# A change to a kernel

A Trainium2 kernel in raw Bass. Each change is traced through the code before it is run; then its result is given, and at the end why.

## The kernel

This version passes the check below. Parts that the changes do not touch are left out, as marked.

~~~python
from contextlib import ExitStack
import concourse.bass as bass
from concourse import mybir
F32 = mybir.dt.float32
F32R = mybir.dt.float32r
BF16 = mybir.dt.bfloat16
I32 = mybir.dt.int32
ALU = mybir.AluOpType
ACT = mybir.ActivationFunctionType
AX = mybir.AxisListType
P = 128
MASKED = -9e15
SLOPE = 0.2
EPS = 1e-5
def resnorm_gat_kernel(nc, x, x_t, adj_t, w1, a_src1, a_dst1, b1, w2, a_src2, a_dst2, b2, w3, a3, out):
    B, N, D = x.shape
    H, F = a_src1.shape
    HF = H * F
# ... lines 19 to 22 left out
    C2 = D + 4
    C2P = C2 // 2
# ... lines 25 to 27 left out
    with ExitStack() as ctx:
        def sb(name, shape, dt=F32):
            return ctx.enter_context(nc.sbuf_tensor(name, shape, dt))
        def sem(name):
            return ctx.enter_context(nc.semaphore(name))
        ident = sb("ident", [P, P])
# ... lines 34 to 45 left out
        mask0, mask1 = sb("mask0", [P, 2, N], BF16), sb("mask1", [P, 2, N], BF16)
        mask_t = sb("mask_t", [P, N], BF16)
        att1, att2, att3 = sb("att1", [P, 2 * H]), sb("att2", [P, 2]), sb("att3", [P, 2])
        xl = sb("xl", [P, C1])
        xl_hi, xl_lo = sb("xl_hi", [P, HF], F32R), sb("xl_lo", [P, HF], F32R)
        z1, e1, p1 = sb("z1", [P, H, N]), sb("e1", [P, H, N]), sb("p1", [P, H, N])
# ... lines 52 to 59 stand in the diff
        top2, ntop2, nmax2 = sb("top2", [P, 1]), sb("ntop2", [P, 1]), sb("nmax2", [P, 1])
# ... lines 61 to 66 stand in the diff
        top3, ntop3, nmax3 = sb("top3", [P, 1]), sb("ntop3", [P, 1]), sb("nmax3", [P, 1])
        den3, rden3 = sb("den3", [P, 1]), sb("rden3", [P, 1])
        relu3, x1_relu3, y3 = sb("relu3", [P, D]), sb("x1_relu3", [P, D]), sb("y3", [P, D])
        res = sb("res", [P, 2, D])
        ln2, ln3 = sb("ln2", [P, 16]), sb("ln3", [P, 16])
        wide = ctx.enter_context(nc.psum_tensor("wide", [P, 3, 512], F32))
        pair = ctx.enter_context(nc.psum_tensor("pair", [P, 2, 512], F32))
        heads = ctx.enter_context(nc.psum_tensor("heads", [P, 2, 512], F32))
        score = ctx.enter_context(nc.psum_tensor("score", [P, 512], F32))
        vectors_in, bias_in = sem("vectors_in"), sem("bias_in")
# ... lines 77 to 79 left out
        raw_pads, product_used, raw_att, w_hi_made, w_lo_made = sem("raw_pads"), sem("product_used"), sem("raw_att"), sem("w_hi_made"), sem("w_lo_made")
        (xt_hi_s, xt_lo_s, x_b2_s, mask_t_s, mask0_s, mask1_s) = map(
            sem, ("xt_hi_s", "xt_lo_s", "x_b2_s", "mask_t_s", "mask0_s", "mask1_s"))
        (xw1_s, bcast1_s, pt1_s, av1_s, ht_s) = map(sem, ("xw1_s", "bcast1_s", "pt1_s", "av1_s", "ht_s"))
        (hw2_s, bcast2_s, pt2_s, av2_s, x1t_s) = map(sem, ("hw2_s", "bcast2_s", "pt2_s", "av2_s", "x1t_s"))
        (xw3_s, bcast3_s, av3_s) = map(sem, ("xw3_s", "bcast3_s", "av3_s"))
# ... lines 86 to 92 stand in the diff
        (y2_s, bn2_s, mv2_s, ve2_s, lnv2_s, guess2_s, step2_s, factor2_s, rstd2_s, x1_s, x1_hi_s, x1_lo_s) = map(
            sem, ("y2_s", "bn2_s", "mv2_s", "ve2_s", "lnv2_s", "guess2_s", "step2_s", "factor2_s", "rstd2_s",
                  "x1_s", "x1_hi_s", "x1_lo_s"))
        (att3_s, wh_hi_s, wh_lo_s, top3_s, ntop3_s, nmax3_s, z3_s, e3_s, p3_s, rden3_s, p3_hi_s, p3_lo_s) = map(
            sem, ("att3_s", "wh_hi_s", "wh_lo_s", "top3_s", "ntop3_s", "nmax3_s", "z3_s", "e3_s", "p3_s",
                  "rden3_s", "p3_hi_s", "p3_lo_s"))
        (relu3_s, x1_relu3_s, y3_s, bn3_s, mv3_s, ve3_s, lnv3_s, guess3_s, step3_s, factor3_s, rstd3_s, res_s) = map(
            sem, ("relu3_s", "x1_relu3_s", "y3_s", "bn3_s", "mv3_s", "ve3_s", "lnv3_s", "guess3_s", "step3_s",
                  "factor3_s", "rstd3_s", "res_s"))
        def live(g):
            return not isinstance(g, int) or 0 <= g < B
        def wait(eng, s, g, per=1, short=0):
            if not isinstance(g, int) or g >= 0:
                eng.wait_ge(s, g * per + (per - short))
# ... lines 107 to 117 left out
        def weight_tiles():
            for kt in range(KT1):
                yield "w1", kt, C1, w1_hi[:, kt, :], w1_lo[:, kt, :], w1
            for kt in range(KT2):
                yield "w2", kt, C2, w2_hi[:, kt, :], w2_lo[:, kt, :], w2
# ... lines 123 to 129 stand in the diff
        def _(sp):
            def rows(v, n):
                return v.unsqueeze(0).broadcast_to([P, n])
            sp.dma_start(a_src1_rows[:, :], rows(a_src1.rearrange("h f -> (h f)"), HF)).then_inc(vectors_in, 16)
            sp.dma_start(a_dst1_rows[:, :], rows(a_dst1.rearrange("h f -> (h f)"), HF)).then_inc(vectors_in, 16)
# ... lines 135 to 176 left out
        def _(pe):
            pe.wait_ge(consts_made, 1)
            def split_matmul(dst, k, kts, lhs, rhs, last=None):
                n = 0
                for a, b in ((0, 0), (0, 1), (1, 0)):
                    for ch, d in enumerate(dst):
                        mm = pe.matmul(d, lhs[a], rhs[b](ch), start=(k == 0 and n == 0),
# ... lines 184 to 186 left out
            def xw1(g, c, kts):
                if not live(g):
                    return
                if kts[0] == 0:
                    if isinstance(g, int) and g == 0:
                        pe.wait_ge(w_hi_made, KT1)
# ... lines 193 to 200 stand in the diff
                        (xt_hi[:, c, k * P:(k + 1) * P], xt_lo[:, c, k * P:(k + 1) * P]),
                        (lambda ch: w1_hi[:, k, ch * C1P:(ch + 1) * C1P],
                         lambda ch: w1_lo[:, k, ch * C1P:(ch + 1) * C1P]))
                if kts[-1] == KT1 - 1:
                    mm.then_inc(xw1_s, 1)
            def hw2(g, kts):
                if not live(g):
                    return
                if kts[0] == 0:
                    if isinstance(g, int) and g == 0:
# ... lines 211 to 217 stand in the diff
                        wait(pe, ht_hi_s, g, 2, half)
                        wait(pe, ht_lo_s, g, 2, half)
                    mm = split_matmul(
                        [pair[:, ch, 0:C2P] for ch in range(2)], k, KT2,
                        (ht_hi[:, k * P:(k + 1) * P], ht_lo[:, k * P:(k + 1) * P]),
                        (lambda ch: w2_hi[:, k, ch * C2P:(ch + 1) * C2P],
                         lambda ch: w2_lo[:, k, ch * C2P:(ch + 1) * C2P]))
                if kts[-1] == KT2 - 1:
                    mm.then_inc(hw2_s, 1)
            def xw3(g, kts):
                if not live(g):
                    return
                if kts[0] == 0:
                    if isinstance(g, int) and g == 0:
                        pe.wait_ge(w_hi_made, TILES)
                        pe.wait_ge(w_lo_made, TILES)
                    wait(pe, x1_hi_s, g)
                    wait(pe, x1_lo_s, g)
                    if not isinstance(g, int) or g + 2 < B:
                        wait(pe, xl_s, g + 2)
                for k in kts:
                    mm = split_matmul(
                        [wide[:, ch, 0:C2P] for ch in range(2)], k, KT3,
                        (x1_hi[:, k * P:(k + 1) * P], x1_lo[:, k * P:(k + 1) * P]),
                        (lambda ch: w3_hi[:, k, ch * C2P:(ch + 1) * C2P],
                         lambda ch: w3_lo[:, k, ch * C2P:(ch + 1) * C2P]))
                if kts[-1] == KT3 - 1:
                    mm.then_inc(xw3_s, 1)
            def spread(dst, col, mask, n, done):
                for k in range(n):
                    pe.matmul(dst[:, k * N:(k + 1) * N], col[:, k:k + 1].broadcast_to([P, P]), ident[:, :],
                              is_transpose=True, start=(k == 0), stop=False, skip_group_check=True)
                pe.matmul(dst[:, 0:n * N].rearrange("p (k s) -> p k s", k=n), ident_b[:, :],
                          mask.unsqueeze(1).broadcast_to([P, n, N]), start=False, stop=True,
                          skip_group_check=True).then_inc(done, 1)
            def bcast1(g, c):
# ... lines 254 to 267 stand in the diff
                    wait(pe, mask1_s, g)
# ... lines 269 to 282 stand in the diff
                    wait(pe, p1_lo_s, g)
                    wait(pe, xl_hi_s, g)
                    wait(pe, xl_lo_s, g)
                    for k in range(H):
                        dst = heads[:, k // 2, (k % 2) * F:(k % 2 + 1) * F]
                        cols = slice(k * F, (k + 1) * F)
                        for n, (a, b) in enumerate(((p1_hi, xl_hi), (p1_hi, xl_lo), (p1_lo, xl_hi))):
                            mm = pe.matmul(dst, a[:, k, :], b[:, cols], start=(n == 0), stop=(n == 2),
                                           skip_group_check=True)
# ... lines 292 to 302 left out
            def av_wide(dst, p_hi, p_lo, v_hi, v_lo, done):
                for n, (a, b) in enumerate(((p_hi, v_hi), (p_hi, v_lo), (p_lo, v_hi))):
                    mm = pe.matmul(dst, a[:, :], b[:, 0:D], start=(n == 0), stop=(n == 2))
                mm.then_inc(done, 1)
            def av2(g):
                if live(g):
                    wait(pe, p2_hi_s, g)
                    wait(pe, p2_lo_s, g)
# ... lines 311 to 323 stand in the diff
                if live(g):
                    wait(pe, p3_hi_s, g)
                    wait(pe, p3_lo_s, g)
                    wait(pe, wh_hi_s, g)
                    wait(pe, wh_lo_s, g)
# ... lines 329 to 369 stand in the diff
                    wait(act, nmax3_s, g)
                    wait(act, p3_lo_s, g - 1)
                    wait(act, rden3_s, g - 1)
                    act.activation(p3[:, :], e3[:, :], ACT.Exp, bias=nmax3[:, 0:1],
                                   accum_out=den3[:, 0:1]).then_inc(p3_s, 1)
                    wait(act, rden3_s, g)
                    wait(act, av3_s, g - 1)
                    act.activation(p3_hi[:, :], p3[:, :], ACT.Copy, scale=rden3[:, 0:1]).then_inc(p3_hi_s, 1)
            def x1_halves(g):
# ... lines 379 to 392 stand in the diff
                    wait(act, xw1_s, g - 2)
                    act.activation(xt_hi[:, c, :], xt[:, c, :], ACT.Copy).then_inc(xt_hi_s, 1)
            def root_guess(g, ln, ve_s, lnv_s, guess_s):
                if live(g):
                    wait(act, ve_s, g)
                    act.activation(ln[:, 9:10], ln[:, 8:9], ACT.Ln).then_inc(lnv_s, 1)
                    wait(act, lnv_s, g)
                    act.activation(ln[:, 10:11], ln[:, 9:10], ACT.Exp, scale=-0.5).then_inc(guess_s, 1)
            def relu_part3(g):
                if live(g):
                    wait(act, av3_s, g)
                    wait(act, x1_relu3_s, g - 1)
                    act.activation(relu3[:, :], pair[:, 0, :], ACT.Relu, scale=1.0 - SLOPE).then_inc(relu3_s, 1)
            def xl_halves(g):
                if live(g):
# ... lines 408 to 418 stand in the diff
                                       accum_out=den1[:, k:k + 1]).then_inc(p1_s, 1)
            def p1_halves(g):
                if live(g):
                    wait(act, pt1_s, g)
# ... lines 423 to 434 stand in the diff
                    wait(act, nmax2_s, g)
                    wait(act, pt2_s, g - 1)
                    wait(act, rden2_s, g - 1)
                    act.activation(p2[:, :], e2[:, :], ACT.Exp, bias=nmax2[:, 0:1],
                                   accum_out=den2[:, 0:1]).then_inc(p2_s, 1)
            def p2_halves(g):
# ... lines 441 to 477 stand in the diff
            dve.wait_ge(vectors_in, 5 * 16)
            dve.memset(b1_rows[:, HF:C1], 0.0).then_inc(raw_pads, 1)
            product = 0
            for t, (name, kt, cols, _hi, _lo, _src) in enumerate(weight_tiles()):
# ... lines 482 to 496 left out
                for j, (vec, at, n) in enumerate(vecs):
# ... lines 498 to 500 left out
                    scratch = ex[:, j * n % HF:j * n % HF + n]
                    dve.tensor_tensor_reduce(scratch, raw[:, at:at + n], vec, 1.0, 0.0, ALU.mult, ALU.add,
                                             raw[:, base + j:base + j + 1]).then_inc(product_used, 1)
                dve.wait_ge(product_used, product)
# ... lines 505 to 521 stand in the diff
            def make_mask1(g, c):
                if live(g):
                    wait(dve, bcast3_s, g - 2)
                    mask_of(mask1[:, c, :], g, c, mask1_s)
# ... lines 526 to 528 left out
                    mask_of(mask_t[:, :], g, c, mask_t_s)
            def att_wh(g):
# ... lines 531 to 602 stand in the diff
                                             op0=ALU.mult, op1=ALU.subtract).then_inc(p3_lo_s, 1)
            def x1_rest(g):
# ... lines 605 to 669 stand in the diff
                    wait(dve, av1_s, g - 1, 2)
# ... lines 671 to 715 stand in the diff
        def _(pool):
            pool.memset(ident[:, :], 0.0).then_inc(ident_zero, 1)
            pool.wait_ge(ident_zero, 1)
            pool.affine_select(out=ident[:, :], in_=ident[:, :], compare_op=ALU.not_equal, fill=1.0, base=0,
# ... lines 720 to 744 left out
            def xl_rest(g):
                if live(g):
                    wait(pool, xl_hi_s, g)
                    wait(pool, av1_s, g - 1, 2)
                    pool.tensor_tensor(xl_lo[:, :], xl[:, 0:HF], xl_hi[:, :], ALU.subtract).then_inc(xl_lo_s, 1)
            def xt_rest(g, c):
                if live(g):
# ... lines 752 to 765 stand in the diff
           L0_gnn_att_dst2, L0_gnn_b2, L1_gnn_W, L1_gnn_a):
    import numpy as np
# ... lines 768 to 770 left out
    B, N, D = x.shape
# ... lines 772 to 789 left out
~~~

## The check

Each version is built for the chip and then run in the instruction-level simulator with its race detector on. The run must end, and the outputs must be finite and agree with the reference within bounds. A version can fail by a data race, a semaphore race, a deadlock, NaN or inf, wrong values, a read of memory that it has not written, or a refusal by the build. The simulator fills memory that was never written with NaN and refuses most reads of bytes that still belong to an earlier tile.

## Change 1, to the kernel above

~~~diff
--- before.py
+++ after.py
@@ -52,8 +52,10 @@
         p1_hi, p1_lo = sb("p1_hi", [P, H, N], F32R), sb("p1_lo", [P, H, N], F32R)
         top1, ntop1, nmax1 = sb("top1", [P, H]), sb("ntop1", [P, H]), sb("nmax1", [P, H])
         den1, rden1 = sb("den1", [P, H]), sb("rden1", [P, H])
-        ex, exm, h = sb("ex", [P, HF]), sb("exm", [P, HF]), sb("h", [P, HF])
+        p1_n = sb("p1_n", [P, H, N])
+        neg, ex, h = sb("neg", [P, HF]), sb("ex", [P, HF]), sb("h", [P, HF])
         ht_hi, ht_lo = sb("ht_hi", [P, HF], F32R), sb("ht_lo", [P, HF], F32R)
+        x2 = sb("x2", [P, C2])
         x2_hi, x2_lo = sb("x2_hi", [P, C2], F32R), sb("x2_lo", [P, C2], F32R)
         z2, e2, p2 = sb("z2", [P, N]), sb("e2", [P, N]), sb("p2", [P, N])
         p2_hi, p2_lo = sb("p2_hi", [P, N], F32R), sb("p2_lo", [P, N], F32R)
@@ -61,6 +63,7 @@
         den2, rden2 = sb("den2", [P, 1]), sb("rden2", [P, 1])
         y2, x1 = sb("y2", [P, D]), sb("x1", [P, 2, D])
         x1_hi, x1_lo = sb("x1_hi", [P, D], F32R), sb("x1_lo", [P, D], F32R)
+        wh = sb("wh", [P, C2])
         wh_hi, wh_lo = sb("wh_hi", [P, C2], F32R), sb("wh_lo", [P, C2], F32R)
         z3, e3, p3 = sb("z3", [P, N]), sb("e3", [P, N]), sb("p3", [P, N])
         p3_hi, p3_lo = sb("p3_hi", [P, N], F32R), sb("p3_lo", [P, N], F32R)
@@ -86,7 +89,8 @@
         (att1_s, xl_s, xl_hi_s, xl_lo_s) = map(sem, ("att1_s", "xl_s", "xl_hi_s", "xl_lo_s"))
         (top1_s, ntop1_s, nmax1_s, z1_s, e1_s, p1_s, rden1_s, p1_hi_s, p1_lo_s) = map(
             sem, ("top1_s", "ntop1_s", "nmax1_s", "z1_s", "e1_s", "p1_s", "rden1_s", "p1_hi_s", "p1_lo_s"))
-        (ex_s, exm_s, h_s, ht_hi_s, ht_lo_s) = map(sem, ("ex_s", "exm_s", "h_s", "ht_hi_s", "ht_lo_s"))
+        (p1_n_s, neg_s, ex_s, h_s, ht_hi_s, ht_lo_s) = map(sem, ("p1_n_s", "neg_s", "ex_s", "h_s", "ht_hi_s", "ht_lo_s"))
+        x2_s, wh_s = sem("x2_s"), sem("wh_s")
         (att2_s, x2_hi_s, x2_lo_s, top2_s, ntop2_s, nmax2_s, z2_s, e2_s, p2_s, rden2_s, p2_hi_s, p2_lo_s) = map(
             sem, ("att2_s", "x2_hi_s", "x2_lo_s", "top2_s", "ntop2_s", "nmax2_s", "z2_s", "e2_s", "p2_s",
                   "rden2_s", "p2_hi_s", "p2_lo_s"))
@@ -123,7 +127,7 @@
             for kt in range(KT3):
                 yield "w3", kt, C2, w3_hi[:, kt, :], w3_lo[:, kt, :], w3
         TILES = KT1 + KT2 + KT3
-        a_src1_rows, a_dst1_rows = h, exm
+        a_src1_rows, a_dst1_rows = h, neg
         a2_rows, a3_rows = res, x1
         block = ctx.enter_context(nc.Block())
         @block.sync
@@ -193,8 +197,8 @@
                         pe.wait_ge(w_lo_made, KT1)
                     wait(pe, xt_hi_s, g)
                     wait(pe, xt_lo_s, g)
-                    wait(pe, wh_hi_s, g - 3)
-                    wait(pe, wh_lo_s, g - 3)
+                    wait(pe, wh_s, g - 3)
+                    wait(pe, p2_lo_s, g - 2)
                 for k in kts:
                     mm = split_matmul(
                         [wide[:, ch, 0:C1P] for ch in range(3)], k, KT1,
@@ -211,7 +215,8 @@
                         pe.wait_ge(w_hi_made, KT1 + KT2)
                         pe.wait_ge(w_lo_made, KT1 + KT2)
                     wait(pe, y3_s, g - 2)
-                    wait(pe, x1_lo_s, g - 1)
+                    wait(pe, z3_s, g - 2)
+                    wait(pe, top3_s, g - 2)
                 for k in kts:
                     if k in (0, KT2 // 2):
                         half = 1 if k == 0 else 0
@@ -254,14 +259,13 @@
                 if live(g):
                     wait(pe, att1_s, g)
                     wait(pe, mask0_s, g)
-                    wait(pe, p2_lo_s, g - 2)
+                    wait(pe, p1_lo_s, g - 1)
                     spread(score, att1, mask0[:, c, :], H, bcast1_s)
             def bcast2(g, c):
                 if live(g):
                     wait(pe, att2_s, g)
-                    if not isinstance(g, int) or g + 1 < B:
-                        wait(pe, p1_lo_s, g + 1)
-                    spread(score, att2, mask0[:, c, :], 1, bcast2_s)
+                    wait(pe, x1_lo_s, g - 1)
+                    spread(wide[:, 2, :], att2, mask0[:, c, :], 1, bcast2_s)
             def bcast3(g, c):
                 if live(g):
                     wait(pe, att3_s, g)
@@ -269,14 +273,14 @@
                     spread(pair[:, 1, :], att3, mask1[:, c, :], 1, bcast3_s)
             def pt1(g):
                 if live(g):
-                    wait(pe, p1_s, g, H)
+                    wait(pe, p1_n_s, g)
                     for k in range(H):
-                        mm = pe.transpose(score[:, k * N:(k + 1) * N], p1[:, k, :], ident[:, :])
+                        mm = pe.transpose(score[:, k * N:(k + 1) * N], p1_n[:, k, :], ident[:, :])
                     mm.then_inc(pt1_s, 1)
             def pt2(g):
                 if live(g):
                     wait(pe, p2_s, g)
-                    pe.transpose(score[:, 0:N], p2[:, :], ident[:, :]).then_inc(pt2_s, 1)
+                    pe.transpose(wide[:, 2, 0:N], p2[:, :], ident[:, :]).then_inc(pt2_s, 1)
             def av1(g):
                 if live(g):
                     wait(pe, p1_hi_s, g)
@@ -311,13 +315,13 @@
                     wait(pe, x2_hi_s, g)
                     wait(pe, x2_lo_s, g)
                     av_wide(pair[:, 0, :], p2_hi, p2_lo, x2_hi, x2_lo, av2_s)
-            def x1t(g):
+            def x1t(g, c):
                 if live(g):
                     wait(pe, x1_s, g)
-                    wait(pe, z3_s, g - 1)
-                    wait(pe, top3_s, g - 1)
+                    if not isinstance(g, int) or g + 2 < B:
+                        wait(pe, xl_s, g + 2)
                     for k in range(KT3):
-                        mm = pe.transpose(pair[:, 1, k * P:(k + 1) * P], x1[:, c2(g), k * P:(k + 1) * P],
+                        mm = pe.transpose(wide[:, 2, k * P:(k + 1) * P], x1[:, c, k * P:(k + 1) * P],
                                           ident[:, :])
                     mm.then_inc(x1t_s, 1)
             def av3(g):
@@ -329,41 +333,45 @@
                     if not isinstance(g, int) or g + 1 < B:
                         wait(pe, y2_s, g + 1)
                     av_wide(pair[:, 0, :], p3_hi, p3_lo, wh_hi, wh_lo, av3_s)
-            parity = [0]
-            def c2(g):
-                return parity[0]
             def step(i, c):
-                parity[0] = c
                 xw1(i, c, [0])
                 bcast3(i - 3, 1 - c)
                 xw1(i, c, [1, 2])
-                x1t(i - 2)
                 ht(i - 1)
+                xw1(i, c, [3])
                 av3(i - 3)
-                xw1(i, c, [3])
                 hw2(i - 1, [0, 1])
                 bcast1(i, c)
-                hw2(i - 1, [2, 3, 4, 5, 6, 7])
+                hw2(i - 1, [2, 3, 4, 5])
+                x1t(i - 2, c)
+                hw2(i - 1, [6, 7])
+                xw3(i - 2, [0])
                 pt1(i)
-                xw3(i - 2, [0, 1])
                 bcast2(i - 1, 1 - c)
+                xw3(i - 2, [1, 2])
                 av1(i)
-                xw3(i - 2, [2])
                 pt2(i - 1)
                 xw3(i - 2, [3])
                 av2(i - 1)
             run(pe, step)
         @block.scalar
         def _(act):
+            act.preload_act_table_set("natural_log_exp_and_others")
             for t, (_n, kt, cols, hi, _lo, _src) in enumerate(weight_tiles()):
                 act.wait_ge(raw_att, t + 1)
                 act.activation(hi, w_raw[:, t % 2, 0:cols], ACT.Copy).then_inc(w_hi_made, 1)
+            def wh_copy(g):
+                if live(g):
+                    wait(act, att3_s, g)
+                    wait(act, wh_lo_s, g - 1)
+                    wait(act, wh_hi_s, g - 1)
+                    act.activation(wh[:, :].rearrange("p (a b) -> p a b", a=2), wide[:, 0:2, 0:C2P],
+                                   ACT.Copy).then_inc(wh_s, 1)
             def wh_halves(g):
                 if live(g):
-                    wait(act, att3_s, g)
+                    wait(act, wh_s, g)
                     wait(act, av3_s, g - 1)
-                    act.activation(wh_hi[:, :].rearrange("p (a b) -> p a b", a=2), wide[:, 0:2, 0:C2P],
-                                   ACT.Copy).then_inc(wh_hi_s, 1)
+                    act.activation(wh_hi[:, :], wh[:, :], ACT.Copy).then_inc(wh_hi_s, 1)
             def exp3(g):
                 if live(g):
                     wait(act, e3_s, g)
@@ -379,14 +387,14 @@
                 if live(g):
                     wait(act, x1t_s, g)
                     wait(act, xw3_s, g - 1)
-                    act.activation(x1_hi[:, :], pair[:, 1, :], ACT.Copy).then_inc(x1_hi_s, 1)
+                    act.activation(x1_hi[:, :], wide[:, 2, :], ACT.Copy).then_inc(x1_hi_s, 1)
             def ht_halves(g):
                 if live(g):
                     for half in range(2):
                         wait(act, ht_s, g, 2, 1 - half)
                         wait(act, hw2_s, g - 1)
                         act.activation(ht_hi[:, half * 512:(half + 1) * 512], heads[:, half, :],
-                                       ACT.Copy).then_inc(ht_hi_s, 1)
+                                       ACT.Copy, bias=-1.0).then_inc(ht_hi_s, 1)
             def xt_halves(g, c):
                 if live(g):
                     wait_dma(act, xt_in, g, c)
@@ -408,11 +416,19 @@
                     wait(act, xl_s, g)
                     wait(act, av1_s, g - 1, 2)
                     act.activation(xl_hi[:, :], xl[:, 0:HF], ACT.Copy).then_inc(xl_hi_s, 1)
+            def project1(g):
+                if live(g):
+                    wait(act, top1_s, g)
+                    wait(act, e1_s, g - 1)
+                    for k in range(H):
+                        last = act.activation(z1[:, k, :], score[:, k * N:(k + 1) * N], ACT.Identity,
+                                              bias=att1[:, H + k:H + k + 1])
+                    last.then_inc(z1_s, 1)
             def exp1(g):
                 if live(g):
                     wait(act, e1_s, g)
                     wait(act, nmax1_s, g)
-                    wait(act, pt1_s, g - 1)
+                    wait(act, p1_n_s, g - 1)
                     wait(act, rden1_s, g - 1)
                     for k in range(H):
                         act.activation(p1[:, k, :], e1[:, k, :], ACT.Exp, bias=nmax1[:, k:k + 1],
@@ -423,12 +439,18 @@
                     wait(act, av1_s, g - 1, 2)
                     act.activation(p1_hi[:, :, :].rearrange("p a b -> p (a b)"), score[:, :],
                                    ACT.Copy).then_inc(p1_hi_s, 1)
+            def x2_copy(g):
+                if live(g):
+                    wait(act, att2_s, g)
+                    wait(act, x2_lo_s, g - 1)
+                    wait(act, x2_hi_s, g - 1)
+                    act.activation(x2[:, :].rearrange("p (a b) -> p a b", a=2), pair[:, :, 0:C2P],
+                                   ACT.Copy).then_inc(x2_s, 1)
             def x2_halves(g):
                 if live(g):
-                    wait(act, att2_s, g)
+                    wait(act, x2_s, g)
                     wait(act, av2_s, g - 1)
-                    act.activation(x2_hi[:, :].rearrange("p (a b) -> p a b", a=2), pair[:, :, 0:C2P],
-                                   ACT.Copy).then_inc(x2_hi_s, 1)
+                    act.activation(x2_hi[:, :], x2[:, :], ACT.Copy).then_inc(x2_hi_s, 1)
             def exp2(g):
                 if live(g):
                     wait(act, e2_s, g)
@@ -441,37 +463,40 @@
                 if live(g):
                     wait(act, pt2_s, g)
                     wait(act, av2_s, g - 1)
-                    act.activation(p2_hi[:, :], score[:, 0:N], ACT.Copy).then_inc(p2_hi_s, 1)
-            def elu_exp(g, banks):
-                if live(g):
-                    wait(act, rden1_s, g)
-                    wait(act, exm_s, g - 1, 2)
-                    for b in banks:
-                        wait(act, av1_s, g, 2, 1 - b)
-                        for k in (2 * b, 2 * b + 1):
-                            last = act.activation(ex[:, k * F:(k + 1) * F],
-                                                  heads[:, b, (k % 2) * F:(k % 2 + 1) * F],
-                                                  ACT.Exp, scale=rden1[:, k:k + 1])
-                        last.then_inc(ex_s, 1)
+                    act.activation(p2_hi[:, :], wide[:, 2, 0:N], ACT.Copy).then_inc(p2_hi_s, 1)
+            def elu_negative(g, b):
+                if live(g):
+                    if isinstance(g, int) and g == 0 and b == 0:
+                        act.wait_ge(raw_att, TILES)
+                    wait(act, av1_s, g, 2, 1 - b)
+                    wait(act, ex_s, g - 1, 2)
+                    cols = slice(b * 512, (b + 1) * 512)
+                    act.activation(neg[:, cols], heads[:, b, :], ACT.Relu, scale=-1.0).then_inc(neg_s, 1)
+                    wait(act, neg_s, g, 2, 1 - b)
+                    wait(act, h_s, g - 1, 2)
+                    act.activation(ex[:, cols], neg[:, cols], ACT.Exp, scale=-1.0).then_inc(ex_s, 1)
             def step(i, c):
                 if isinstance(i, int) and i == 0:
                     xt_halves(0, 0)
+                wh_copy(i - 3)
+                root_guess(i - 2, ln2, ve2_s, lnv2_s, guess2_s)
                 wh_halves(i - 3)
-                root_guess(i - 2, ln2, ve2_s, lnv2_s, guess2_s)
                 exp3(i - 3)
-                x1_halves(i - 2)
                 ht_halves(i - 1)
                 relu_part3(i - 3)
                 xl_halves(i)
+                project1(i)
                 root_guess(i - 3, ln3, ve3_s, lnv3_s, guess3_s)
                 exp1(i)
+                x1_halves(i - 2)
+                x2_copy(i - 1)
+                p1_halves(i)
                 xt_halves(i + 1, 1 - c)
                 x2_halves(i - 1)
-                p1_halves(i)
                 exp2(i - 1)
-                elu_exp(i, [0])
+                elu_negative(i, 0)
                 p2_halves(i - 1)
-                elu_exp(i, [1])
+                elu_negative(i, 1)
             run(act, step)
         @block.vector
         def _(dve):
@@ -505,17 +530,31 @@
                 dve.sem_inc(raw_att, 1)
                 dve.wait_ge(raw_att, t + 1)
             dve.wait_ge(bias_in, 2 * 16)
-            def top_of(dst, src, bc_s, top_s, g, n):
-                wait(dve, bc_s, g)
-                dve.tensor_reduce(dst[:, 0:n], src, AX.X, ALU.max).then_inc(top_s, 1)
-            def negative_max(g, top, dst_col, ntop, nmax, top_s, ntop_s, nmax_s, p_s, per):
-                wait(dve, top_s, g)
-                dve.scalar_tensor_tensor(out=ntop[:, :], in0=top[:, :], scalar=-1.0, in1=dst_col,
-                                         op0=ALU.mult, op1=ALU.subtract).then_inc(ntop_s, 1)
-                wait(dve, ntop_s, g)
-                wait(dve, p_s, g - 1, per)
-                dve.scalar_tensor_tensor(out=nmax[:, :], in0=ntop[:, :], scalar=SLOPE, in1=ntop[:, :],
-                                         op0=ALU.mult, op1=ALU.min).then_inc(nmax_s, 1)
+            def top_of(g, dst, src, bc_s, top_s):
+                if live(g):
+                    wait(dve, bc_s, g)
+                    dve.tensor_reduce(dst, src, AX.X, ALU.max).then_inc(top_s, 1)
+            def negative_top(g, top, dst_col, ntop, top_s, ntop_s):
+                if live(g):
+                    wait(dve, top_s, g)
+                    dve.scalar_tensor_tensor(out=ntop[:, :], in0=top[:, :], scalar=-1.0, in1=dst_col,
+                                             op0=ALU.mult, op1=ALU.subtract).then_inc(ntop_s, 1)
+            def negative_max(g, ntop, nmax, ntop_s, nmax_s, p_s, per):
+                if live(g):
+                    wait(dve, ntop_s, g)
+                    wait(dve, p_s, g - 1, per)
+                    dve.scalar_tensor_tensor(out=nmax[:, :], in0=ntop[:, :], scalar=SLOPE, in1=ntop[:, :],
+                                             op0=ALU.mult, op1=ALU.min).then_inc(nmax_s, 1)
+            def project(g, z, src, dst_col, e_s, z_s):
+                if live(g):
+                    wait(dve, e_s, g - 1)
+                    dve.tensor_scalar(z[:, :], src, dst_col, None, ALU.add).then_inc(z_s, 1)
+            def leaky(g, z, e, z_s, e_s, p_s, per):
+                if live(g):
+                    wait(dve, z_s, g)
+                    wait(dve, p_s, g - 1, per)
+                    dve.scalar_tensor_tensor(out=e, in0=z, scalar=SLOPE, in1=z,
+                                             op0=ALU.mult, op1=ALU.max).then_inc(e_s, 1)
             def mask_of(dst, g, c, done):
                 wait_dma(dve, adj_in, g, c)
                 dve.tensor_scalar(dst, adj[:, c, :], 0.0, MASKED, ALU.is_le, ALU.mult).then_inc(done, 1)
@@ -531,72 +570,59 @@
                 if live(g):
                     wait(dve, xw3_s, g)
                     dve.tensor_copy(att3[:, :], wide[:, 1, S2:S2 + 2]).then_inc(att3_s, 1)
-            def wh_rest(g):
-                if live(g):
-                    wait(dve, wh_hi_s, g)
-                    wait(dve, av3_s, g - 1)
-                    dve.tensor_tensor(wh_lo[:, :].rearrange("p (a b) -> p a b", a=2), wide[:, 0:2, 0:C2P],
-                                      wh_hi[:, :].rearrange("p (a b) -> p a b", a=2),
-                                      ALU.subtract).then_inc(wh_lo_s, 1)
-            def elu(g):
-                if live(g):
-                    for b in range(2):
-                        wait(dve, ex_s, g, 2, 1 - b)
-                        wait(dve, h_s, g - 1, 2)
-                        dve.tensor_scalar(exm[:, b * 512:(b + 1) * 512], ex[:, b * 512:(b + 1) * 512], 1.0, -1.0,
-                                          ALU.min, ALU.add).then_inc(exm_s, 1)
-                        wait(dve, exm_s, g, 2, 1 - b)
-                        wait(dve, ht_s, g - 1, 2)
-                        for k in (2 * b, 2 * b + 1):
-                            last = dve.scalar_tensor_tensor(
-                                out=h[:, k * F:(k + 1) * F], in0=heads[:, b, (k % 2) * F:(k % 2 + 1) * F],
-                                scalar=rden1[:, k:k + 1], in1=exm[:, k * F:(k + 1) * F],
-                                op0=ALU.mult, op1=ALU.max)
-                        last.then_inc(h_s, 1)
-            def scores3(g):
-                if live(g):
-                    top_of(top3, pair[:, 1, 0:N], bcast3_s, top3_s, g, 1)
-                    negative_max(g, top3, att3[:, 1:2], ntop3, nmax3, top3_s, ntop3_s, nmax3_s, p3_s, 1)
-                    dve.tensor_scalar(z3[:, :], pair[:, 1, 0:N], att3[:, 1:2], None, ALU.add).then_inc(z3_s, 1)
-                    wait(dve, z3_s, g)
-                    wait(dve, p3_s, g - 1)
-                    dve.scalar_tensor_tensor(out=e3[:, :], in0=z3[:, :], scalar=SLOPE, in1=z3[:, :],
-                                             op0=ALU.mult, op1=ALU.max).then_inc(e3_s, 1)
+            def elu(g, b):
+                if live(g):
+                    wait(dve, ex_s, g, 2, 1 - b)
+                    wait(dve, ht_s, g - 1, 2)
+                    cols = slice(b * 512, (b + 1) * 512)
+                    dve.scalar_tensor_tensor(out=h[:, cols], in0=heads[:, b, :], scalar=0.0, in1=ex[:, cols],
+                                             op0=ALU.max, op1=ALU.add).then_inc(h_s, 1)
             def residual2(g, c):
                 if live(g):
                     wait(dve, av2_s, g)
                     wait(dve, x_b2_s, g)
                     dve.scalar_tensor_tensor(out=y2[:, :], in0=pair[:, 0, :], scalar=rden2[:, 0:1],
                                              in1=x_b2[:, c, :], op0=ALU.mult, op1=ALU.add).then_inc(y2_s, 1)
-                    moments(g, ln2, y2, y2_s, bn2_s, mv2_s, ve2_s)
-            def moments(g, ln, y, y_s, bn_s, mv_s, ve_s):
-                wait(dve, y_s, g)
-                dve.bn_stats(ln[:, 0:6], y[:, :]).then_inc(bn_s, 1)
-                dve.wait_ge(bias_in, 2 * 16)
-                wait(dve, bn_s, g)
-                dve.bn_aggr(ln[:, 6:8], ln[:, 0:6]).then_inc(mv_s, 1)
-                wait(dve, mv_s, g)
-                dve.tensor_scalar(ln[:, 8:9], ln[:, 7:8], EPS, None, ALU.add).then_inc(ve_s, 1)
-            def refine_root(g, ln, guess_s, step_s, factor_s, rstd_s):
-                wait(dve, guess_s, g)
-                dve.scalar_tensor_tensor(out=ln[:, 11:12], in0=ln[:, 10:11], scalar=ln[:, 10:11], in1=ln[:, 8:9],
-                                         op0=ALU.mult, op1=ALU.mult).then_inc(step_s, 1)
-                wait(dve, step_s, g)
-                dve.tensor_scalar(ln[:, 12:13], ln[:, 11:12], -0.5, 1.5, ALU.mult, ALU.add).then_inc(factor_s, 1)
-                wait(dve, factor_s, g)
-                dve.tensor_tensor(ln[:, 13:14], ln[:, 12:13], ln[:, 10:11], ALU.mult).then_inc(rstd_s, 1)
-                wait(dve, rstd_s, g)
+            def statistics(g, ln, y, y_s, bn_s):
+                if live(g):
+                    wait(dve, y_s, g)
+                    dve.bn_stats(ln[:, 0:6], y[:, :]).then_inc(bn_s, 1)
+            def mean_variance(g, ln, bn_s, mv_s):
+                if live(g):
+                    dve.wait_ge(bias_in, 2 * 16)
+                    wait(dve, bn_s, g)
+                    dve.bn_aggr(ln[:, 6:8], ln[:, 0:6]).then_inc(mv_s, 1)
+            def add_eps(g, ln, mv_s, ve_s):
+                if live(g):
+                    wait(dve, mv_s, g)
+                    dve.tensor_scalar(ln[:, 8:9], ln[:, 7:8], EPS, None, ALU.add).then_inc(ve_s, 1)
+            def newton_step(g, ln, guess_s, step_s):
+                if live(g):
+                    wait(dve, guess_s, g)
+                    dve.scalar_tensor_tensor(out=ln[:, 11:12], in0=ln[:, 10:11], scalar=ln[:, 10:11],
+                                             in1=ln[:, 8:9], op0=ALU.mult, op1=ALU.mult).then_inc(step_s, 1)
+            def newton_factor(g, ln, step_s, factor_s):
+                if live(g):
+                    wait(dve, step_s, g)
+                    dve.tensor_scalar(ln[:, 12:13], ln[:, 11:12], -0.5, 1.5, ALU.mult,
+                                      ALU.add).then_inc(factor_s, 1)
+            def newton_root(g, ln, factor_s, rstd_s):
+                if live(g):
+                    wait(dve, factor_s, g)
+                    dve.tensor_tensor(ln[:, 13:14], ln[:, 12:13], ln[:, 10:11], ALU.mult).then_inc(rstd_s, 1)
             def normalise2(g, c):
                 if live(g):
-                    refine_root(g, ln2, guess2_s, step2_s, factor2_s, rstd2_s)
+                    wait(dve, rstd2_s, g)
                     wait(dve, x1_relu3_s, g - 2)
                     dve.tensor_scalar(x1[:, c, :], y2[:, :], ln2[:, 6:7], ln2[:, 13:14],
                                       ALU.subtract, ALU.mult).then_inc(x1_s, 1)
+            def denominator(g, den, rden, p_s, per, used_s, rden_s):
+                if live(g):
+                    wait(dve, p_s, g, per)
+                    wait(dve, used_s, g - 1)
+                    dve.reciprocal(rden[:, :], den[:, :]).then_inc(rden_s, 1)
             def p3_rest(g):
                 if live(g):
-                    wait(dve, p3_s, g)
-                    wait(dve, p3_hi_s, g - 1)
-                    dve.reciprocal(rden3[:, :], den3[:, :]).then_inc(rden3_s, 1)
                     wait(dve, p3_hi_s, g)
                     wait(dve, av3_s, g - 1)
                     dve.scalar_tensor_tensor(out=p3_lo[:, :], in0=p3[:, :], scalar=rden3[:, 0:1], in1=p3_hi[:, :],
@@ -605,65 +631,43 @@
                 if live(g):
                     wait(dve, x1_hi_s, g)
                     wait(dve, xw3_s, g - 1)
-                    dve.tensor_tensor(x1_lo[:, :], pair[:, 1, :], x1_hi[:, :], ALU.subtract).then_inc(x1_lo_s, 1)
-            def ht_rest(g):
-                if live(g):
-                    for half in range(2):
+                    dve.tensor_tensor(x1_lo[:, :], wide[:, 2, :], x1_hi[:, :], ALU.subtract).then_inc(x1_lo_s, 1)
+            def ht_rest(g, halves):
+                if live(g):
+                    for half in halves:
                         cols = slice(half * 512, (half + 1) * 512)
                         wait(dve, ht_hi_s, g, 2, 1 - half)
                         wait(dve, hw2_s, g - 1)
-                        dve.tensor_tensor(ht_lo[:, cols], heads[:, half, :], ht_hi[:, cols],
-                                          ALU.subtract).then_inc(ht_lo_s, 1)
+                        dve.scalar_tensor_tensor(out=ht_lo[:, cols], in0=heads[:, half, :], scalar=-1.0,
+                                                 in1=ht_hi[:, cols], op0=ALU.add, op1=ALU.subtract).then_inc(ht_lo_s, 1)
             def residual3(g):
                 if live(g):
                     wait(dve, x1_relu3_s, g)
                     dve.scalar_tensor_tensor(out=y3[:, :], in0=pair[:, 0, :], scalar=SLOPE, in1=x1_relu3[:, :],
                                              op0=ALU.mult, op1=ALU.add).then_inc(y3_s, 1)
-                    moments(g, ln3, y3, y3_s, bn3_s, mv3_s, ve3_s)
             def normalise3(g, c):
                 if live(g):
-                    refine_root(g, ln3, guess3_s, step3_s, factor3_s, rstd3_s)
+                    wait(dve, rstd3_s, g)
                     wait_dma(dve, res_out, g - 2, c)
                     dve.tensor_scalar(res[:, c, :], y3[:, :], ln3[:, 6:7], ln3[:, 13:14],
                                       ALU.subtract, ALU.mult).then_inc(res_s, 1)
-            def evacuate1(g):
+            def att_xl(g):
                 if live(g):
                     wait(dve, xw1_s, g)
                     wait(dve, bcast1_s, g - 1)
+                    wait(dve, z1_s, g - 1)
                     dve.tensor_copy(att1[:, :], wide[:, 2, S1:S1 + 2 * H]).then_inc(att1_s, 1)
+            def bias_xl(g):
+                if live(g):
                     wait(dve, xl_hi_s, g - 1)
                     wait(dve, xl_lo_s, g - 1)
                     dve.tensor_tensor(xl[:, :].rearrange("p (a b) -> p a b", a=3), wide[:, :, 0:C1P],
                                       b1_rows[:, :].rearrange("p (a b) -> p a b", a=3),
                                       ALU.add).then_inc(xl_s, 1)
-            def scores1(g):
-                if live(g):
-                    top_of(top1, score[:, :].rearrange("p (k s) -> p k s", k=H), bcast1_s, top1_s, g, H)
-                    wait(dve, att1_s, g)
-                    wait(dve, e1_s, g - 1)
-                    dve.tensor_tensor(z1[:, :, :], score[:, :].rearrange("p (k s) -> p k s", k=H),
-                                      att1[:, H:2 * H].unsqueeze(2).broadcast_to([P, H, N]),
-                                      ALU.add).then_inc(z1_s, 1)
-                    negative_max(g, top1, att1[:, H:2 * H], ntop1, nmax1, top1_s, ntop1_s, nmax1_s, p1_s, H)
-                    wait(dve, z1_s, g)
-                    wait(dve, p1_s, g - 1, H)
-                    dve.scalar_tensor_tensor(out=e1[:, :, :], in0=z1[:, :, :], scalar=SLOPE, in1=z1[:, :, :],
-                                             op0=ALU.mult, op1=ALU.max).then_inc(e1_s, 1)
-            def denominators1(g):
-                if live(g):
-                    wait(dve, p1_s, g, H)
-                    dve.reciprocal(rden1[:, :], den1[:, :]).then_inc(rden1_s, 1)
             def att_h(g):
                 if live(g):
                     wait(dve, hw2_s, g)
                     dve.tensor_copy(att2[:, :], pair[:, 1, S2:S2 + 2]).then_inc(att2_s, 1)
-            def x2_rest(g):
-                if live(g):
-                    wait(dve, x2_hi_s, g)
-                    wait(dve, av2_s, g - 1)
-                    dve.tensor_tensor(x2_lo[:, :].rearrange("p (a b) -> p a b", a=2), pair[:, :, 0:C2P],
-                                      x2_hi[:, :].rearrange("p (a b) -> p a b", a=2),
-                                      ALU.subtract).then_inc(x2_lo_s, 1)
             def p1_rest(g):
                 if live(g):
                     wait(dve, p1_hi_s, g)
@@ -671,45 +675,61 @@
                     dve.tensor_tensor(p1_lo[:, :, :].rearrange("p a b -> p (a b)"), score[:, :],
                                       p1_hi[:, :, :].rearrange("p a b -> p (a b)"),
                                       ALU.subtract).then_inc(p1_lo_s, 1)
-            def scores2(g):
-                if live(g):
-                    top_of(top2, score[:, 0:N], bcast2_s, top2_s, g, 1)
-                    negative_max(g, top2, att2[:, 1:2], ntop2, nmax2, top2_s, ntop2_s, nmax2_s, p2_s, 1)
-                    dve.tensor_scalar(z2[:, :], score[:, 0:N], att2[:, 1:2], None, ALU.add).then_inc(z2_s, 1)
-                    wait(dve, z2_s, g)
-                    wait(dve, p2_s, g - 1)
-                    dve.scalar_tensor_tensor(out=e2[:, :], in0=z2[:, :], scalar=SLOPE, in1=z2[:, :],
-                                             op0=ALU.mult, op1=ALU.max).then_inc(e2_s, 1)
             def p2_rest(g):
                 if live(g):
-                    wait(dve, p2_s, g)
-                    dve.reciprocal(rden2[:, :], den2[:, :]).then_inc(rden2_s, 1)
                     wait(dve, p2_hi_s, g)
                     wait(dve, av2_s, g - 1)
-                    dve.tensor_tensor(p2_lo[:, :], score[:, 0:N], p2_hi[:, :], ALU.subtract).then_inc(p2_lo_s, 1)
+                    dve.tensor_tensor(p2_lo[:, :], wide[:, 2, 0:N], p2_hi[:, :], ALU.subtract).then_inc(p2_lo_s, 1)
+            score_rows = score[:, :].rearrange("p (k s) -> p k s", k=H)
             def step(i, c):
                 if isinstance(i, int) and i == 0:
                     make_mask_t(0, 0)
                 att_wh(i - 3)
-                wh_rest(i - 3)
+                elu(i - 1, 0)
+                elu(i - 1, 1)
                 residual2(i - 2, c)
-                elu(i - 1)
-                scores3(i - 3)
+                top_of(i - 3, top3[:, :], pair[:, 1, 0:N], bcast3_s, top3_s)
+                statistics(i - 2, ln2, y2, y2_s, bn2_s)
+                negative_top(i - 3, top3, att3[:, 1:2], ntop3, top3_s, ntop3_s)
+                project(i - 3, z3, pair[:, 1, 0:N], att3[:, 1:2], e3_s, z3_s)
+                mean_variance(i - 2, ln2, bn2_s, mv2_s)
+                negative_max(i - 3, ntop3, nmax3, ntop3_s, nmax3_s, p3_s, 1)
+                leaky(i - 3, z3[:, :], e3[:, :], z3_s, e3_s, p3_s, 1)
+                add_eps(i - 2, ln2, mv2_s, ve2_s)
+                make_mask1(i - 1, 1 - c)
+                denominator(i - 3, den3, rden3, p3_s, 1, p3_lo_s, rden3_s)
+                newton_step(i - 2, ln2, guess2_s, step2_s)
+                ht_rest(i - 1, [0])
+                newton_factor(i - 2, ln2, step2_s, factor2_s)
+                p3_rest(i - 3)
+                newton_root(i - 2, ln2, factor2_s, rstd2_s)
+                ht_rest(i - 1, [1])
                 normalise2(i - 2, c)
-                p3_rest(i - 3)
+                att_xl(i)
+                bias_xl(i)
+                top_of(i, top1[:, :], score_rows, bcast1_s, top1_s)
+                residual3(i - 3)
+                negative_top(i, top1, att1[:, H:2 * H], ntop1, top1_s, ntop1_s)
+                statistics(i - 3, ln3, y3, y3_s, bn3_s)
+                negative_max(i, ntop1, nmax1, ntop1_s, nmax1_s, p1_s, H)
+                mean_variance(i - 3, ln3, bn3_s, mv3_s)
+                leaky(i, z1[:, :, :], e1[:, :, :], z1_s, e1_s, p1_s, H)
+                add_eps(i - 3, ln3, mv3_s, ve3_s)
                 x1_rest(i - 2)
-                ht_rest(i - 1)
-                make_mask1(i - 1, 1 - c)
-                residual3(i - 3)
-                evacuate1(i)
-                scores1(i)
+                newton_step(i - 3, ln3, guess3_s, step3_s)
                 make_mask_t(i + 1, 1 - c)
+                newton_factor(i - 3, ln3, step3_s, factor3_s)
+                denominator(i, den1, rden1, p1_s, H, p1_n_s, rden1_s)
+                newton_root(i - 3, ln3, factor3_s, rstd3_s)
+                att_h(i - 1)
                 normalise3(i - 3, 1 - c)
-                denominators1(i)
-                att_h(i - 1)
-                x2_rest(i - 1)
                 p1_rest(i)
-                scores2(i - 1)
+                top_of(i - 1, top2[:, :], wide[:, 2, 0:N], bcast2_s, top2_s)
+                project(i - 1, z2, wide[:, 2, 0:N], att2[:, 1:2], e2_s, z2_s)
+                negative_top(i - 1, top2, att2[:, 1:2], ntop2, top2_s, ntop2_s)
+                leaky(i - 1, z2[:, :], e2[:, :], z2_s, e2_s, p2_s, 1)
+                negative_max(i - 1, ntop2, nmax2, ntop2_s, nmax2_s, p2_s, 1)
+                denominator(i - 1, den2, rden2, p2_s, 1, y2_s, rden2_s)
                 p2_rest(i - 1)
             run(dve, step)
         @block.gpsimd
@@ -752,14 +772,33 @@
                     wait(pool, xt_hi_s, g)
                     wait(pool, xw1_s, g - 2)
                     pool.tensor_tensor(xt_lo[:, c, :], xt[:, c, :], xt_hi[:, c, :], ALU.subtract).then_inc(xt_lo_s, 1)
+            def wh_rest(g):
+                if live(g):
+                    wait(pool, wh_hi_s, g)
+                    wait(pool, av3_s, g - 1)
+                    pool.tensor_tensor(wh_lo[:, :], wh[:, :], wh_hi[:, :], ALU.subtract).then_inc(wh_lo_s, 1)
+            def x2_rest(g):
+                if live(g):
+                    wait(pool, x2_hi_s, g)
+                    wait(pool, av2_s, g - 1)
+                    pool.tensor_tensor(x2_lo[:, :], x2[:, :], x2_hi[:, :], ALU.subtract).then_inc(x2_lo_s, 1)
+            def normalise_p1(g):
+                if live(g):
+                    wait(pool, rden1_s, g)
+                    wait(pool, pt1_s, g - 1)
+                    pool.tensor_tensor(p1_n[:, :, :], p1[:, :, :], rden1[:, :].unsqueeze(2).broadcast_to([P, H, N]),
+                                       ALU.mult).then_inc(p1_n_s, 1)
             def step(i, c):
                 if isinstance(i, int) and i == 0:
                     make_mask0(0, 0)
                     xt_rest(0, 0)
+                wh_rest(i - 3)
                 residual_bias(i - 1, 1 - c)
                 residual_relu(i - 3, 1 - c)
                 xl_rest(i)
+                normalise_p1(i)
                 xt_rest(i + 1, 1 - c)
+                x2_rest(i - 1)
                 make_mask0(i + 1, 1 - c)
             run(pool, step)
 def kernel(x, adj, L0_gnn_W1, L0_gnn_att_src1, L0_gnn_att_dst1, L0_gnn_b1, L0_gnn_W2, L0_gnn_att_src2,
~~~

### Trace

1. Hunks in order.
- SBUF: adds p1_n, neg, x2, wh; drops exm. Semaphores: adds p1_n_s, neg_s, x2_s, wh_s; drops exm_s. The prologue alias a_dst1_rows becomes neg.
- PE: xw1 waits wh_s(g-3), p2_lo_s(g-2); hw2 waits z3_s and top3_s(g-2); bcast1 waits p1_lo_s(g-1); bcast2, pt2 and x1t move to wide bank 2; pt1 reads p1_n; step reordered.
- ACT: table preload; wh_copy, x2_copy, project1 (writes z1), elu_negative are new; ht_hi gets bias -1; x1_hi and p2_hi read wide[:,2].
- DVE: chains split into single operations and interleaved; elu becomes max(x,0)+ex; ht_lo subtracts 1; wh_rest and x2_rest leave.
- Pool: wh_rest, x2_rest, normalise_p1.

Notation: `wait(eng,s,g,per,short)` waits for s >= (g+1)*per - short, and is skipped for a negative integer g. The body of `run` is left out.

2. wide bank 2. The PE writes it in step i in this order: xw1(i), x1t(i-2), bcast2(i-1), pt2(i-1), then xw1(i+1). Does each write wait for the readers of the last one?
- xw1(i) is read by att_xl and bias_xl. x1t(i-2) waits xl_s(i) when i<B.
- x1t is read by x1_halves (ACT), then x1_rest (DVE, waits x1_hi_s). bcast2(g) waits x1_lo_s(g-1), and x1_lo follows x1_hi.
- bcast2 is read by top_of and project on DVE. pt2 waits p2_s, which follows e2_s, z2_s and nmax2_s, ntop2_s, top2_s.
- pt2(i-1) is read by p2_halves, then p2_rest. xw1(i+1) waits p2_lo_s(i-1).
- Tail, i=B: xw1(B) is dead and x1t(B-2) skips its wait. The last content is pt2(B-2), but av2(B-2) earlier on PE waited p2_lo_s(B-2). At i=B+1, av2(B-1) does the same.
- Trip i=1: bcast2(0) skips x1_lo_s(-1) and x1t(-1) is dead, so the xl_s(1) wait is absent. The bank holds xw1(1). bcast2(0) waits att2_s(0), incremented by att_h(0), which DVE issues in step 1 long after bias_xl(1). PE's pt1(1), issued just before, waits p1_n_s(1), which follows rden1_s(1), p1_s, e1_s(1). That chain does not name xl_s, but bcast1(1) waited att1_s(1), and the Trainium skill page "PSUM — Partial Sum Buffer" states that the VectorE queue is strict FIFO. This pair is a read followed by a later write, carried through later DVE completions, so it is ordered by the queue only. It stays a small risk.

3. wide banks 0 and 1. xw3(i-2) waits xl_s(i). Its readers are att_wh (DVE) and then wh_copy (ACT, waits att3_s). xw1(i+1) waits wh_s(i-2), which covers both. wh is overwritten only after wh_hi_s and wh_lo_s(g-1); wh_lo after av3_s(g-1). Pool reads SBUF only, which is legal.

4. pair. Bank 1: hw2(i-1), then bcast3(i-2) in step i+1. hw2's bank 1 is now last read by x2_copy on ACT. The printed waits of bcast3(g) are att3_s(g) and mask1_s(g); line 254-268 context shows both, so nothing names x2_s(g+1). Formerly x2_rest(g+1) on DVE preceded att_wh(g) in the DVE queue and had waited x2_hi_s. Is there still a chain? bcast3(i-2) follows av2(i-1) on PE, the last call of step i, and av2(i-1) waits x2_hi_s(i-1), whose activation waits x2_s(i-1). That closes it, and also closes av2's write to bank 0.
- hw2(g) waits z3_s and top3_s(g-2) for bank 1, y3_s(g-2) for bank 0. av3(g) waits y2_s(g+1).

5. score. bcast1(g) waits p1_lo_s(g-1), after p1_hi_s. top_of reads on DVE, project1 on ACT waits top1_s, so the two engines do not meet in the bank. pt1 waits p1_n_s, downstream of e1_s and z1_s. att1 is rewritten after z1_s(g-1) and bcast1_s(g-1). The bias read att1(g) is ordered by att1_s, bcast1_s, top1_s.

6. heads. av1(g) writes, elu_negative reads bank b on ACT, elu reads it on DVE after ex_s, which follows neg_s. ht lines are left out; h_s still rises twice per graph, as does ex_s. Bank 0 on DVE beside bank 1 on ACT is separate. av1(g) over ht(g-1): hw2(g-1) earlier on PE waited both ht_lo halves.

7. Prologue aliases. neg holds a_dst1_rows, and its first write waits raw_att >= TILES. ex is prologue scratch and is covered by the same wait. h is written by DVE after ex_s. New buffers p1_n, x2, wh, neg are each fully written before their first read.

8. Same-engine hazards whose waits moved.
- z3: project waits e3_s(g-1); the bcast3 wait came from top_of, earlier on the same sequencer. att3(g) is ordered through bcast3's wait on att3_s. The same holds for z2.
- rden1(g) waits p1_n_s(g-1); p1(g) waits p1_n_s(g-1) and rden1_s(g-1); p1_n waits rden1_s(g) and pt1_s(g-1).
- rden2 waits y2_s(g-1); rden3 waits p3_lo_s(g-1), which waited p3_hi_s. residual2's read of rden2(g): av2_s follows p2_lo_s, issued after the reciprocal; the old code had the identical distance, and several DVE operations intervene.
- y2, ln2 and ln3 keep their semaphore chains, each stage waiting for the previous one.

9. Deadlock, steady step i. DVE att_wh, elu and residual2 need step i-1 work; ACT finished elu_negative there. top_of(3) needs bcast3, which follows xw1[0]; that waits wh_s(i-3), ACT's first call, after att_wh. add_eps(2) releases root_guess, then wh_halves, exp3. exp3 waits rden3, which DVE issues next after make_mask1. ht needs h_s, already done; ht_halves follows exp3; ht_rest follows. av3 needs p3_lo and Pool's wh_lo, both available. hw2[0,1] waits y3_s(i-3), and in DVE order residual3(i-3) stands after `top_of(i, top1...)`. top_of(i) waits bcast1_s(i). In PE order `hw2(i - 1, [0, 1])` precedes `bcast1(i, c)`. Test of the index: hw2(g) with g=i-1 runs `wait(pe, y3_s, g - 2)`, that is y3_s(i-3), which residual3(i-3) increments in the same step i. In the old DVE order residual3(i-3) came before evacuate1(i) and scores1(i), so there was no cycle. Now DVE blocks at top_of(i) for bcast1(i), while PE blocks at hw2(i-1) for y3(i-3), which DVE issues only after top_of(i).

10. Numbers. i=1: hw2(0) waits y3_s(-2), skipped. i=2: y3_s(-1), skipped. i=3: hw2(2) waits y3_s >= 1; residual3(0) is issued in DVE step 3, behind top_of(3) waiting bcast1_s >= 4; bcast1(3) sits behind hw2(2) on PE. y3_s has no other increment. The cycle needs graph 3 live, so B >= 4; with B = 3, top_of(3) is dead and the cycle is absent. B is not printed; the four-deep pipeline suggests a larger batch.

11. Values: max(x,0)+exp(-relu(-x))-1 equals elu(x), the -1 is applied after the transpose in both halves, and p1 is normalised before pt1. Build: Copy with a float bias and the table preload are new forms; the Trainium skill does not say whether the builder accepts them. SBUF grows by about 2+2.0+2.0 KiB per partition; the total cannot be formed.

12. Weighing. The cycle of steps 9 and 10 holds on every schedule at i=3 when B >= 4. Before it come only possibilities: a build refusal, or the queue-only order at i=1 in step 2. The forecast is a deadlock in step 3 between PE hw2(2) and DVE top_of(3).

Verdict before the run: it deadlocks (chance of passing: 4 in 100).

### Result

The version deadlocked.

~~~text
DeadlockException: Deadlock detected!
simulate(): machine quiescent with 9 timeline(s) still parked — deadlock:
  Core 0: DVE waits for PE, PE waits for DVE.
  The program has branches, so an instruction said to be still to come may never run.
  Core 0: DVE is stuck at I-4044 (TensorReduce, kernel.py:536): bcast1_s (Sem127) is 3 and must be >= 4. PE I-744 (Matmult, kernel.py:255) would add 1, but comes 19 instructions after I-723, where PE is stuck; 8 more instructions would add to it.
  Core 0: PE is stuck at I-723 (EventSemaphore, just before kernel.py:187): y3_s (Sem198) is 0 and must be >= 1. DVE I-4046 (TensorScalarPtr, kernel.py:646) would add 1, but comes 1 instruction after I-4044, where DVE is stuck; 11 more instructions would add to it.
  Core 0: PL is stuck at I-5433 (EventSemaphore, just before kernel.py:789): rden1_s (Sem149) is 3 and must be >= 4. DVE I-4074 (Reciprocal, kernel.py:623) would add 1, but comes 18 instructions after I-4044, where DVE is stuck; 8 more instructions would add to it.
  Core 0: SP is stuck at I-135 (DMACopy, kernel.py:176): res_s (Sem207) is 0 and must be >= 1. DVE I-4080 (TensorScalarPtr, kernel.py:652) would add 1, but comes 21 instructions after I-4044, where DVE is stuck; 11 more instructions would add to it.
  Core 0: ACT is stuck at I-2786 (EventSemaphore, just before kernel.py:424): top1_s (Sem143) is 3 and must be
~~~

## Trying a fix

Steps 9 and 10 found it: DVE I-4044 is `top_of(i, top1...)` with bcast1_s at 3 of 4, PE I-723 is hw2(2) with y3_s at 0 of 1. Putting `residual3(i - 3)` ahead of that reduction breaks the cycle and keeps the new PE order.

~~~diff
--- before.py
+++ after.py
@@ -708,6 +708,6 @@
                 att_xl(i)
                 bias_xl(i)
+                residual3(i - 3)
                 top_of(i, top1[:, :], score_rows, bcast1_s, top1_s)
-                residual3(i - 3)
                 negative_top(i, top1, att1[:, H:2 * H], ntop1, top1_s, ntop1_s)
                 statistics(i - 3, ln3, y3, y3_s, bn3_s)
~~~

residual3(0) needs av3(0), relu_part3(0) and the Pool residual. PE issues av3 before hw2(2), and DVE has already issued p3_rest(0), both ht_rest halves and bias_xl(3), so y3_s can rise before bcast1(3). No count or buffer changes. Pool's left-out waits could still hide a cycle, and code past i=3 has not run, tail included; the printed waits close there, so a pass is likely. Chance of passing: 85 in 100.

The patched version passed the check.

The pass confirms that `residual3(i - 3)` ahead of `top_of(i, top1[:, :], ...)` ends the cycle and that nothing later in this run fails; the patched version was not run on a chip. It cures the fault: no wait is dropped. It gives up one interleaving, since `top_of(i)` now stands behind the wait for x1_relu3_s(i-3). The Pool waits that the forecast left open are still not printed. No printed line shows another place to mend.

## Why change 1 failed

Each engine issues in program order and stops at an unmet `wait_ge`, as the code's calls show, so an increment must not stand behind a wait for something that the waiting engine issues later. `hw2` holds its wait so that `residual3` has read `pair[:, 0, :]` before the overwrite. Before the change DVE called `residual3(i - 3)` ahead of `evacuate1(i)` and `scores1(i)`.

A chip would hang too (not run): the Trainium skill page "Debugging Trainium Hangs" names unsatisfiable semaphore waits as a cause.

The trace in hindsight. Steps 9 and 10 decided it, with the right cause. Step 2 is false at "ordered by the queue only": a semaphore chain exists. ACT runs `wait(act, xl_s, g)` in `xl_halves(1)` before `exp1(1)`, and p1_s, rden1_s and p1_n_s lead to `pt1(1)`, issued before `bcast2(0)`. It is no fault, and step 12 is wrong to list this "queue-only order at i=1" as a possible failure. Step 8 is false at "the identical distance": in a full step the old DVE order has three operations between the reciprocal into `rden2` and `residual2` (p2_lo, att_wh, wh_rest), and the new one has four (p2_lo, att_wh, two elu). No fault follows from it. The failing run settles that graph 3 is live (B >= 4, unprinted and guessed in step 10) and that the build accepts the biased Copy and the table preload of step 11. Step 6 rested on the left-out `ht` lines, step 10 on the left-out `run`; the pass of the patched version shows no fault in either.

To carry over. When a change reorders one engine's calls in a hand-synchronised software pipeline, resolve every cross-engine wait, kept or new, to the step and position of its increment, and check that no call ahead of that increment waits, directly or through other engines, on something the engine waiting for it issues after that wait. Include the first trip at which the wait in question is no longer skipped for a negative index; here that is i=3 for `y3_s`, while other waits are still skipped.
